# A change to a kernel

A Trainium2 kernel in raw Bass. Each change is traced through the code before it is run; then its result is given, and at the end why.

## The inputs

From the reference program:

~~~python
kernel_name = 'mk_flamingo_gated_d1_seqx_r4_8085e8'
~~~

The reference program's inputs, by name, type and shape:

~~~text
x: float32 [32, 100, 512]
ctx_1024: float32 [32, 361, 256]
g_xattn: float32 [1]
g_ffn: float32 [1]
L0_xattn_Wq: float32 [512, 2048]
L0_xattn_Wk: float32 [256, 2048]
L0_xattn_Wv: float32 [256, 2048]
L0_xattn_Wo: float32 [2048, 512]
L0_xattn_gq: float32 [128]
L0_xattn_gk: float32 [128]
L0_ffn_w_gate: float32 [2048, 512]
L0_ffn_w_up: float32 [2048, 512]
L0_ffn_w_down: float32 [512, 2048]
~~~

## The kernel

This version passes the check below. Parts that the changes do not touch are left out, as marked.

~~~python
import concourse.bass as bass
from concourse import mybir
from contextlib import ExitStack
F32 = mybir.dt.float32
BF16 = mybir.dt.bfloat16
ALU = mybir.AluOpType
ACT = mybir.ActivationFunctionType
AX_X = mybir.AxisListType.X
EPS = 1e-5
ROUND = 1.5 * 2.0 ** 23
QMAX = 127.0
def started(value):
    return not isinstance(value, int) or value > 0
def product(pe, out, w_hi, w_lo, m_hi, m_lo, first, last):
    pe.matmul(out, w_hi, m_hi, start=first, stop=False)
    pe.matmul(out, w_hi, m_lo, start=False, stop=False)
    return pe.matmul(out, w_lo, m_hi, start=False, stop=last)
def attention_block(nc, x, ctx, g_xattn, wq, wk, wv, wo, gq, gk, x1):
    B, SQ, DM = x.shape
    _, SK, DC = ctx.shape
    D = gq.shape[0]
    INNER = wq.shape[1]
    H = INNER // D
    P = 128
    PAIRS = B // 2
    QT = 2 * SQ
    G = 4
    NG = H // G
    UNITS = 2 * NG
    CM = DM // P
    CC = DC // P
    KVT = -(-SK // P)
    KV = [min(P, SK - t * P) for t in range(KVT)]
    SKP = SK + SK % 2
    SKF = KVT * P
    SQR = -(-SQ // 16) * 16
    NT = DM // P
    TWO = 2
    QD = G // TWO
    YB = NT // TWO
    PIECE = INNER // 2
# ... lines 42 to 73 left out
    def has_keys(u, last):
        return u + 2 < UNITS or not last
    def has_scores(u, last):
        return u + 1 < UNITS or not last
    def has_mixed(u, last):
        return u < UNITS or not last
    def more_queries(u, last):
        return u % 2 == 1 and ((u + 3) // 2 < NG or not last)
    AT_FIRST = {k: n for n, k in enumerate(shared_uses(True, False))}
    AT_LOOP = {k: n for n, k in enumerate(shared_uses(False, False))}
    AT_LAST = {k: n for n, k in enumerate(shared_uses(False, True))}
    USES = len(AT_LOOP)
    assert USES % 2 == 0
    def use(i, key):
        if isinstance(i, int) and i < 0:
            return AT_FIRST[key], AT_FIRST[key] % 2
        last = isinstance(i, int) and i == PAIRS - 1
        k = (AT_LAST if last else AT_LOOP)[key] + len(AT_FIRST)
        return i * USES + k, k % 2
    def unit(i, u):
        return i * UNITS + u
    def head(i, u, h):
        return i * (UNITS * G) + (u * G + h)
    def tile(i, u, t):
        return i * (UNITS * KVT) + (u * KVT + t)
    def keys_turned(i, u):
        return i * (UNITS // 2 * KVT * 16) + (u // 2 + 1) * (KVT * 16)
    def probs_turned(i, u):
        return i * (UNITS // 2 * 32) + (u // 2 + 1) * 32
    with ExitStack() as stack:
        def sb(name, shape, dt):
            return stack.enter_context(nc.sbuf_tensor(name, shape, dt))
        def sem(name):
            return stack.enter_context(nc.semaphore(name))
# ... lines 108 to 120 left out
        STAGES = len(slots)
# ... lines 122 to 126 left out
        ctxT_hi, ctxT_lo = sb("ctxT_hi", [P, 2, CC, SKP], BF16), sb("ctxT_lo", [P, 2, CC, SKP], BF16)
        xin = sb("xin", [SQ, 2, DM], F32)
        xT_hi, xT_lo = sb("xT_hi", [P, CM, QT], BF16), sb("xT_lo", [P, CM, QT], BF16)
        qT_hi, qT_lo = sb("qT_hi", [P, 2, G, QT], BF16), sb("qT_lo", [P, 2, G, QT], BF16)
# ... lines 131 to 133 left out
        yT = sb("yT", [P, NT, QT], F32)
        xres = sb("xres", [SQ, 2, DM], F32)
        ident, ones = sb("ident", [P, P], F32), sb("ones", [P, 2], F32)
        minus_half, zeros = sb("minus_half", [P, 2 * G], F32), sb("zeros", [P, P], BF16)
# ... lines 138 to 145 left out
        def bank(name):
            return stack.enter_context(nc.psum_tensor(name, [P, 512], F32))
# ... lines 148 to 157 left out
        x_in = [sem(f"x_in{b}") for b in range(2)]
        xres_in = [sem(f"xres_in{b}") for b in range(2)]
        x1_out = [sem(f"x1_out{b}") for b in range(2)]
        nat_hi_done, nat_ready = sem("nat_hi_done"), sem("nat_ready")
# ... lines 162 to 177 left out
        for w, hi, lo, n in ((wk, wk_hi, wk_lo, CC), (wq, wq_hi, wq_lo, CM), (wv, wv_hi, wv_lo, CC)):
# ... lines 179 to 181 left out
            if hi is wk_hi:
                WK_PIECES = len(pieces)
            if hi is wq_hi:
                WQ_PIECES = len(pieces)
        wo_heads = wo.rearrange("(h p) n -> p h n", p=P)
        PER = PIECE // DM
        for h in range(0, H, PER):
            pieces.append((wo_heads[:, h:h + PER, :], wo_hi[:, h:h + PER, :], wo_lo[:, h:h + PER, :]))
        def staged(n, like):
            s = slots[n % STAGES]
            return s if len(like.shape) == 2 else s.rearrange("p (h n) -> p h n", h=PER)
        block = stack.enter_context(nc.Block())
        @block.sync
        def _(sp):
# ... lines 196 to 198 left out
            def load_ctx(j, b):
                row = (j * 2 + b) * SK
                full = (KVT - 1) * P
                sp.dma_start(ctx_raw[:, b, 0:KVT - 1, :],
                             ctx_rows[bass.ds(row, full), :].rearrange("(t p) d -> p t d", p=P)
                             ).then_inc(ctx_in[b], 16)
                sp.dma_start(ctx_raw[0:KV[-1], b, KVT - 1, :],
                             ctx_rows[bass.ds(row + full, KV[-1]), :]).then_inc(ctx_in[b], 16)
            def load_x(j, b, dst, s):
                sp.dma_start(dst[:, b, :], x_rows[bass.ds((j * 2 + b) * SQ, SQ), :]).then_inc(s[b], 16)
            def store(i, b):
                sp.wait_ge(y_added, i * 2 + (b + 2))
                sp.dma_start(x1[bass.ds((i * 2 + b) * SQ, SQ), :], xres[:, b, :]).then_inc(x1_out[b], 16)
            def turn_keys(i, u, t):
                b, rows = u % 2, -(-KV[t] // 16) * 16
                sp.wait_ge(k_lo_done, tile(i, u, t) + 1)
                sp.sem_inc(sp_passed, 1)
                if t == 0 and started(unit(i, u) - 1):
                    sp.wait_ge(scored, head(i, u - 1, 0))
                    sp.sem_inc(sp_passed, 1)
                sp.dma_start_transpose(kT[:, b, :, :, t * P:t * P + rows].rearrange("p a h s -> p (a h) s"),
                                       ksplit[0:rows, t, :, :].rearrange("s a n -> s (a n)")).then_inc(kT_in[b], 16)
            def turn_probs(i, u, k):
                b = u % 2
                sp.wait_ge(p_lo_done, head(i, u, (k + 1) * TWO))
                sp.sem_inc(sp_passed, 1)
                sp.dma_start_transpose(pT[:, b, k, :, :, :, :].rearrange("p a h t q -> p (a h t) q"),
                                       psplit[:, k, :, :, :].rearrange("q a h s -> q (a h s)")
                                       ).then_inc(pT_in[b], 16)
            for b in range(2):
                load_ctx(0, b)
                load_x(0, b, xin, x_in)
            for n, (src, hi, lo) in enumerate(pieces):
                if n >= STAGES:
# ... lines 233 to 238 left out
            for b in range(2):
                load_x(0, b, xres, xres_in)
            turn_probs(-1, UNITS, 0), turn_probs(-1, UNITS, 1)
            turn_keys(-1, UNITS + 2, 0), turn_keys(-1, UNITS + 2, 1), turn_keys(-1, UNITS + 2, 2)
            turn_probs(-1, UNITS + 1, 0), turn_probs(-1, UNITS + 1, 1)
            def turn(i, u, last):
                if not last and u == 1:
                    for b in range(2):
                        sp.wait_ge(ctxT_hi_done, (i * 2 + b + 1) * CC)
                        sp.sem_inc(sp_passed, 1)
                        sp.wait_ge(nat_ready, (i * 2 + b + 1) * KVT)
                        sp.sem_inc(sp_passed, 1)
                        load_ctx(i + 1, b)
                        sp.wait_ge(xT_hi_done, i * 2 + b + 1)
                        load_x(i + 1, b, xin, x_in)
                if has_keys(u, last):
                    turn_keys(i, u + 2, 0), turn_keys(i, u + 2, 1), turn_keys(i, u + 2, 2)
                if has_scores(u, last):
                    turn_probs(i, u + 1, 0), turn_probs(i, u + 1, 1)
                if u == UNITS:
                    for b in range(2):
                        store(i, b)
                    if not last:
                        for b in range(2):
                            sp.wait_ge(x1_out[b], i * 16 + 16)
                            load_x(i + 1, b, xres, xres_in)
            with sp.Fori(0, PAIRS - 1) as i:
                for u in range(1, UNITS + 1):
                    turn(i, u, False)
            for u in range(1, UNITS + 1):
                turn(PAIRS - 1, u, True)
            for b in range(2):
                sp.wait_ge(x1_out[b], PAIRS * 16)
        @block.tensor
        def _(eng):
            pe = nc.tensor
            def shared_bank(i, key):
                n, k = use(i, key)
                if started(n - 1):
                    eng.wait_ge(shared_free, n - 1)
                return shared_ps[k]
            def keys(i, u, t):
                v = u % UNITS
                hg, b, n = v // 2, v % 2, tile(i, u, t)
                if t == 0 and v < 2:
                    first = isinstance(i, int) and i < 0
                    eng.wait_ge(shared_free, use(i if first or u >= UNITS else i - 1, ("ctx", b, CC - 1))[0] + 1)
                if started(n - 1):
# ... lines 287 to 293 left out
            def scores(i, u, h):
                v, n = u % UNITS, head(i, u, h)
                b, g = v % 2, v // 2 % 2
                if h == 0:
                    eng.wait_ge(kT_in[b], keys_turned(i, u))
                if started(n - 1):
                    eng.wait_ge(exp_done, n - 1)
                qs = slice(b * SQ, (b + 1) * SQ)
                product(pe, score_ps[h % 2][0:SQ, 0:SK], qT_hi[:, g, h, qs], qT_lo[:, g, h, qs],
                        kT[:, b, 0, h, 0:SK], kT[:, b, 1, h, 0:SK], True, True).then_inc(scored, 1)
            def mixed(i, u, c):
                v = u % UNITS
                b = v % 2
                ps = shared_bank(i, ("m", u, c))
                if c == 0:
                    eng.wait_ge(nat_ready, ((i + u // UNITS) * 2 + b + 1) * KVT)
                    eng.wait_ge(pT_in[b], probs_turned(i, u))
                for t in range(KVT):
                    cols, rows = slice(c * P, (c + 1) * P), slice(0, KV[t])
                    last = product(pe, ps[:, 0:G * SQ], nat_hi[rows, b, t, cols], nat_lo[rows, b, t, cols],
                                   pT[rows, b, :, 0, :, t, 0:SQ], pT[rows, b, :, 1, :, t, 0:SQ], t == 0, t == KVT - 1)
                last.then_inc(shared_done, 1)
            def turn_ctx(i, b, c):
                ps = shared_bank(i, ("ctx", b, c))
                if c == 0:
                    eng.wait_ge(ctx_in[b], (i + 2) * 32)
                for t in range(KVT):
                    last = pe.transpose(ps[:, t * P:t * P + KV[t]],
                                        ctx_raw[0:KV[t], b, t, c * P:(c + 1) * P], ident[0:KV[t], 0:KV[t]])
                last.then_inc(shared_done, 1)
            def turn_x(i, b):
                ps = shared_bank(i, ("x", b))
                eng.wait_ge(xhat_ready, (i + 1) * 2 + b + 1)
                for c in range(CM):
                    last = pe.transpose(ps[:, c * SQ:(c + 1) * SQ], xin[:, b, c * P:(c + 1) * P], ident[0:SQ, 0:SQ])
                last.then_inc(shared_done, 1)
            def queries(i, u, k):
                hg = (u + 3) // 2
                ps = shared_bank(i, ("q", u, k))
                if hg == NG and k == 0:
                    eng.wait_ge(shared_free, use(i, ("x", 1))[0] + 1)
                for j in range(TWO):
                    h = hg % NG * G + k * TWO + j
                    for c in range(CM):
                        last = product(pe, ps[:, j * QT:(j + 1) * QT], wq_hi[:, c, h * D:(h + 1) * D],
                                       wq_lo[:, c, h * D:(h + 1) * D], xT_hi[:, c, :], xT_lo[:, c, :],
                                       c == 0, c == CM - 1)
                last.then_inc(shared_done, 1)
            def query_squares(i, u):
                ps = shared_bank(i, ("qss", u))
                eng.wait_ge(q_sq_done, i * (NG * QD) + ((u + 3) // 2 + 1) * QD)
                for b in range(2):
                    for h in range(G):
                        last = pe.matmul(ps[0:SQ, b * G + h:b * G + h + 1], qsq[:, h, b * SQ:(b + 1) * SQ],
                                         ones[:, 0:1], start=True, stop=True)
                last.then_inc(shared_done, 1)
            def heads_out(i, u, k):
                hg = (u - 2) // 2
                ps = shared_bank(i, ("o", u, k))
                if k == 0:
                    eng.wait_ge(shared_free, use(i, ("m", u - 1, CC - 1))[0] + 1)
                for j in range(TWO):
                    h = k * TWO + j
                    cols = slice((hg * G + h) * D, (hg * G + h + 1) * D)
                    for c in range(CC):
                        last = product(pe, ps[:, j * QT:(j + 1) * QT], wv_hi[:, c, cols], wv_lo[:, c, cols],
                                       uT_hi[:, c, h, :], uT_lo[:, c, h, :], c == 0, c == CC - 1)
                last.then_inc(shared_done, 1)
            def project(i, u, m):
                hg = (u - 2) // 2
                out = y_ps[m // TWO][:, m % TWO * QT:(m % TWO + 1) * QT]
                if hg == 0 and m % TWO == 0:
                    eng.wait_ge(y_added, i * 2 + 1)
                    pe.matmul(y_ps[m // TWO][:, 0:TWO * QT], zeros[:, :], wk_hi[:, 0, 0:TWO * QT],
                              start=True, stop=False)
                for h in range(G):
                    if m == 0 and h % TWO == 0:
# ... lines 371 to 376 left out
            def turn_y(i, b):
                eng.wait_ge(y_free, (i + 1) * YB)
                for m in range(NT):
                    last = pe.transpose(y_ps[b][0:SQ, m * P:(m + 1) * P], yT[:, m, b * SQ:(b + 1) * SQ], ident[:, :])
                last.then_inc(y_turned, 1)
            def first_turn(i, u):
                keys(i, u + 2, 0), keys(i, u + 2, 1)
                scores(i, u + 1, 0), scores(i, u + 1, 1)
                keys(i, u + 2, 2)
                scores(i, u + 1, 2), scores(i, u + 1, 3)
                mixed(i, u, 0), mixed(i, u, 1)
            def two_turns(i, u, last):
                v = u + 1
                ku, su, qu = has_keys(u, last), has_scores(u, last), more_queries(u, last)
                kv, sv, mv = has_keys(v, last), has_scores(v, last), has_mixed(v, last)
                turn_b0 = turn_b1 = u == UNITS - 3 and not last
                new_x = u == UNITS - 5 and not last
                if ku:
                    keys(i, u + 2, 0), keys(i, u + 2, 1)
# ... lines 396 to 461 left out
            for u in range(1, UNITS, 2):
                two_turns(PAIRS - 1, u, True)
        @block.scalar
        def _(eng):
            act = nc.scalar
            def copy(out, in_):
                return act.activation(out, in_, ACT.Copy)
            def keys_square(i, u, t):
                eng.wait_ge(keys_done, tile(i, u, t) + 1)
                act.activation(ksq[0:KV[t], (u + t) % 2, :], keys_ps[(u + t) % 2][0:KV[t], :],
                               ACT.Square).then_inc(ksq_done, 1)
            def keys_hi(i, u, t):
                eng.wait_ge(khat_done, tile(i, u, t) + 1)
                if t == 0 and started(unit(i, u)):
                    eng.wait_ge(kT_in[1 - u % 2], keys_turned(i, u - 1))
                copy(ksplit[0:KV[t], t, 0, :], khat[0:KV[t], (u + t) % 2, :]).then_inc(k_hi_done, 1)
            def softmax_exp(i, u, h):
                v = u % UNITS
                b, r = v % 2, v % 2 * G + h
                eng.wait_ge(nbias_done, head(i, u, h) + 1)
                act.activation(prob[:, b, h, :], score_ps[h % 2][0:SQ, 0:SK], ACT.Exp, bias=nbias[:, b, h:h + 1],
                               scale=qrs[:, v // 2 % 2, r:r + 1], accum_out=den[:, b, h:h + 1]).then_inc(exp_done, 1)
            def probs_hi(i, u, h):
                b = u % 2
                if h == 0 and started(unit(i, u)):
                    eng.wait_ge(pT_in[1 - b], probs_turned(i, u - 1))
                eng.wait_ge(rden_done, head(i, u, h) + 1)
                act.activation(psplit[0:SQ, h // TWO, 0, h % TWO, 0:SK], prob[:, b, h, :], ACT.Copy,
                               scale=rden[:, b, h:h + 1]).then_inc(p_hi_done, 1)
            def mixed_hi(i, u, c):
                n, k = use(i, ("m", u, c))
                eng.wait_ge(shared_done, n + 1)
                copy(uT_hi[:, c, :, (u % 2) * SQ:(u % 2 + 1) * SQ],
                     shared_ps[k][:, 0:G * SQ].rearrange("p (h q) -> p h q", h=G)).then_inc(u_hi_done, 1)
            def turn_ctx_hi(i, b, c):
                n, k = use(i, ("ctx", b, c))
                eng.wait_ge(shared_done, n + 1)
                copy(ctxT_hi[:, b, c, 0:SK], shared_ps[k][:, 0:SK]).then_inc(ctxT_hi_done, 1)
            def turn_x_hi(i, b):
                n, k = use(i, ("x", b))
                eng.wait_ge(shared_done, n + 1)
                copy(xT_hi[:, :, b * SQ:(b + 1) * SQ],
                     shared_ps[k][:, 0:CM * SQ].rearrange("p (c q) -> p c q", c=CM)).then_inc(xT_hi_done, 1)
            def queries_square(i, u, k):
                n, p = use(i, ("q", u, k))
                eng.wait_ge(shared_done, n + 1)
                act.activation(qsq[:, k * TWO:(k + 1) * TWO, :],
                               shared_ps[p][:, 0:TWO * QT].rearrange("p (h q) -> p h q", h=TWO),
                               ACT.Square).then_inc(q_sq_done, 1)
            def queries_hi(i, u, k):
                n, p = use(i, ("q", u, k))
                g, heads = (u + 3) // 2 % 2, slice(k * TWO, (k + 1) * TWO)
                eng.wait_ge(shared_done, n + 1)
                ps = shared_ps[p][:, 0:TWO * QT].rearrange("p (h q) -> p h q", h=TWO)
                act.activation(qT_hi[:, g, heads, :], ps, ACT.Copy, scale=gqk[:, 0:1]).then_inc(q_hi_done, 1)
            def heads_out_hi(i, u, k):
                n, p = use(i, ("o", u, k))
                eng.wait_ge(shared_done, n + 1)
                copy(oT_hi[:, k * TWO:(k + 1) * TWO, :],
                     shared_ps[p][:, 0:TWO * QT].rearrange("p (h q) -> p h q", h=TWO)).then_inc(o_hi_done, 1)
            def first_turn(i, u):
                keys_square(i, u + 2, 0), keys_square(i, u + 2, 1), keys_hi(i, u + 2, 0)
                softmax_exp(i, u + 1, 0), softmax_exp(i, u + 1, 1)
                keys_square(i, u + 2, 2), keys_hi(i, u + 2, 1), keys_hi(i, u + 2, 2)
                probs_hi(i, u + 1, 0), softmax_exp(i, u + 1, 2), probs_hi(i, u + 1, 1), softmax_exp(i, u + 1, 3)
                mixed_hi(i, u, 0)
                probs_hi(i, u + 1, 2), probs_hi(i, u + 1, 3)
                mixed_hi(i, u, 1)
            def two_turns(i, u, last):
                v = u + 1
                ku, su, qu = has_keys(u, last), has_scores(u, last), more_queries(u, last)
                kv, sv, mv = has_keys(v, last), has_scores(v, last), has_mixed(v, last)
                turn_b0 = turn_b1 = u == UNITS - 3 and not last
                new_x = u == UNITS - 5 and not last
                if ku:
                    keys_square(i, u + 2, 0), keys_square(i, u + 2, 1)
# ... lines 538 to 609 left out
            def weights_hi(first, end):
                for n in range(first, end):
                    src, hi, lo = pieces[n]
                    eng.wait_ge(w_in[n % STAGES], 16 * (n // STAGES + 1))
                    copy(hi, staged(n, hi)).then_inc(w_hi_done, 1)
# ... lines 615 to 633 left out
            for u in range(1, UNITS, 2):
                two_turns(PAIRS - 1, u, True)
        @block.vector
        def _(eng):
            dve = nc.vector
            def low(out, in_, hi):
                return dve.tensor_tensor(out, in_, hi, ALU.subtract)
            def sum_keys(i, u, t):
                k = (u + t) % 2
                eng.wait_ge(ksq_done, tile(i, u, t) + 1)
                dve.tensor_reduce(kss[0:KV[t], k, :], ksq[0:KV[t], k, :].rearrange("p (h d) -> p h d", h=G),
                                  AX_X, ALU.add).then_inc(kss_done, 1)
            def scale_keys(i, u, t):
                k, n = (u + t) % 2, tile(i, u, t)
                eng.wait_ge(krs_done, n + 1)
                if started(n - 1):
                    eng.wait_ge(k_lo_done, n - 1)
                rs = krs[0:KV[t], k, :].unsqueeze(2).broadcast_to([KV[t], G, D])
                dve.tensor_tensor(khat[0:KV[t], k, :].rearrange("p (h d) -> p h d", h=G),
                                  keys_ps[k][0:KV[t], :].rearrange("p (h d) -> p h d", h=G),
                                  rs, ALU.mult).then_inc(khat_done, 1)
            def row_max(i, u, h):
                b = u % 2
                eng.wait_ge(scored, head(i, u, h) + 1)
                dve.tensor_reduce(nmax[:, b, h:h + 1], score_ps[h % 2][0:SQ, 0:SK], AX_X, ALU.max,
                                  negate=True).then_inc(nmax_done, 1)
            def row_bias(i, u, h):
                v = u % UNITS
                b, r = v % 2, v % 2 * G + h
                if h == 0:
                    eng.wait_ge(qrs_done, i * NG + u // 2 + 1)
                eng.wait_ge(nmax_done, head(i, u, h) + 1)
                dve.tensor_tensor(nbias[:, b, h:h + 1], nmax[:, b, h:h + 1], qrs[:, v // 2 % 2, r:r + 1],
                                  ALU.mult).then_inc(nbias_done, 1)
            def row_sum(i, u, h):
                b = u % 2
                eng.wait_ge(exp_done, head(i, u, h) + 1)
                dve.reciprocal(rden[:, b, h:h + 1], den[:, b, h:h + 1]).then_inc(rden_done, 1)
            def probs_lo(i, u, h):
                b = u % 2
                eng.wait_ge(p_hi_done, head(i, u, h) + 1)
                dve.scalar_tensor_tensor(out=psplit[0:SQ, h // TWO, 1, h % TWO, 0:SK], in0=prob[:, b, h, :],
                                         scalar=rden[:, b, h:h + 1], in1=psplit[0:SQ, h // TWO, 0, h % TWO, 0:SK],
                                         op0=ALU.mult, op1=ALU.subtract).then_inc(p_lo_done, 1)
            def mixed_lo(i, u, c):
                n, k = use(i, ("m", u, c))
                eng.wait_ge(u_hi_done, i * (UNITS * CC) + (u * CC + c + 1))
                cols = slice((u % 2) * SQ, (u % 2 + 1) * SQ)
                low(uT_lo[:, c, :, cols], shared_ps[k][:, 0:G * SQ].rearrange("p (h q) -> p h q", h=G),
                    uT_hi[:, c, :, cols]).then_inc(shared_free, 1)
            def turn_ctx_lo(i, b, c):
                n, k = use(i, ("ctx", b, c))
                eng.wait_ge(ctxT_hi_done, ((i + 1) * 2 + b) * CC + c + 1)
                low(ctxT_lo[:, b, c, 0:SK], shared_ps[k][:, 0:SK],
                    ctxT_hi[:, b, c, 0:SK]).then_inc(shared_free, 1)
            def turn_x_lo(i, b):
                n, k = use(i, ("x", b))
                eng.wait_ge(xT_hi_done, (i + 1) * 2 + b + 1)
                cols = slice(b * SQ, (b + 1) * SQ)
                low(xT_lo[:, :, cols], shared_ps[k][:, 0:CM * SQ].rearrange("p (c q) -> p c q", c=CM),
                    xT_hi[:, :, cols]).then_inc(shared_free, 1)
            def x_stats(i, b):
                eng.wait_ge(x_in[b], (i + 2) * 16)
                dve.bn_stats(ln_st[:, b, :], xin[:, b, :]).then_inc(ln_st_done, 1)
                eng.wait_ge(ln_st_done, (i + 1) * 2 + b + 1)
                eng.sem_inc(dve_passed, 1)
                dve.bn_aggr(ln_mv[:, b, :], ln_st[:, b, :]).then_inc(ln_mv_done, 1)
            def layernorm(i, b):
                eng.wait_ge(ln_rstd_done, (i + 1) * 2 + b + 1)
                dve.tensor_scalar(xin[:, b, :], xin[:, b, :], ln_mv[:, b, 0:1], ln_rstd[:, b:b + 1],
                                  ALU.subtract, ALU.mult).then_inc(xhat_ready, 1)
            def queries_lo(i, u, k):
                n, p = use(i, ("q", u, k))
                g, heads = (u + 3) // 2 % 2, slice(k * TWO, (k + 1) * TWO)
                eng.wait_ge(q_hi_done, i * (NG * QD) + ((u + 3) // 2 * QD + k + 1))
                dve.scalar_tensor_tensor(out=qT_lo[:, g, heads, :],
                                         in0=shared_ps[p][:, 0:TWO * QT].rearrange("p (h q) -> p h q", h=TWO),
                                         scalar=gqk[:, 0:1], in1=qT_hi[:, g, heads, :], op0=ALU.mult,
                                         op1=ALU.subtract).then_inc(shared_free, 1)
            def query_squares_out(i, u):
                n, k = use(i, ("qss", u))
                eng.wait_ge(shared_done, n + 1)
                if started(i * NG + (u + 3) // 2):
                    eng.wait_ge(qrs_done, i * NG + (u + 3) // 2)
                dve.tensor_scalar(qvar[:, :], shared_ps[k][0:SQ, 0:2 * G], D * EPS, None,
                                  ALU.add).then_inc(shared_free, 1)
            def heads_out_lo(i, u, k):
                n, p = use(i, ("o", u, k))
                eng.wait_ge(o_hi_done, i * (NG * QD) + ((u - 2) // 2 * QD + k + 1))
                low(oT_lo[:, k * TWO:(k + 1) * TWO, :],
                    shared_ps[p][:, 0:TWO * QT].rearrange("p (h q) -> p h q", h=TWO),
                    oT_hi[:, k * TWO:(k + 1) * TWO, :]).then_inc(shared_free, 1)
            def project_out(i, k):
                eng.wait_ge(y_done, i * YB + k + 1)
                dve.tensor_copy(yT[:, k * TWO:(k + 1) * TWO, :],
                                y_ps[k][:, 0:TWO * QT].rearrange("p (h q) -> p h q", h=TWO)).then_inc(y_free, 1)
            def residual(i, b):
                eng.wait_ge(y_turned, i * 2 + (b + 1))
                eng.wait_ge(xres_in[b], i * 16 + 16)
                dve.scalar_tensor_tensor(out=xres[:, b, :], in0=y_ps[b][0:SQ, :], scalar=gate[0:SQ, 0:1],
                                         in1=xres[:, b, :], op0=ALU.mult,
                                         op1=ALU.add).then_inc(y_added, 1)
            def first_turn(i, u):
                sum_keys(i, u + 2, 0), scale_keys(i, u + 2, 0), sum_keys(i, u + 2, 1)
                for h in range(2):
                    row_max(i, u + 1, h), row_bias(i, u + 1, h)
                scale_keys(i, u + 2, 1), sum_keys(i, u + 2, 2), row_sum(i, u + 1, 0), scale_keys(i, u + 2, 2)
                row_max(i, u + 1, 2), row_max(i, u + 1, 3), row_bias(i, u + 1, 2), row_sum(i, u + 1, 1)
                probs_lo(i, u + 1, 0), row_bias(i, u + 1, 3)
                probs_lo(i, u + 1, 1), row_sum(i, u + 1, 2)
                mixed_lo(i, u, 0)
                row_sum(i, u + 1, 3), probs_lo(i, u + 1, 2)
                mixed_lo(i, u, 1)
                probs_lo(i, u + 1, 3)
            def two_turns(i, u, last):
                v = u + 1
                ku, su, qu = has_keys(u, last), has_scores(u, last), more_queries(u, last)
                kv, sv, mv = has_keys(v, last), has_scores(v, last), has_mixed(v, last)
                turn_b0 = turn_b1 = u == UNITS - 3 and not last
                new_x = u == UNITS - 5 and not last
                if ku:
                    sum_keys(i, u + 2, 0), scale_keys(i, u + 2, 0), sum_keys(i, u + 2, 1)
# ... lines 756 to 799 left out
                if turn_b1:
                    turn_ctx_lo(i, 1, 0), turn_ctx_lo(i, 1, 1)
                if u == 1 and not last:
                    x_stats(i, 0)
                if sv:
# ... lines 805 to 818 left out
                if mv:
                    mixed_lo(i, v, 0)
                if u == 1 and not last:
                    x_stats(i, 1)
                if sv:
# ... lines 824 to 828 left out
                if v == UNITS:
                    residual(i, 0), residual(i, 1)
            eng.sem_inc(y_added, 1)
            x_stats(-1, 0), x_stats(-1, 1)
            layernorm(-1, 0), layernorm(-1, 1)
# ... lines 834 to 838 left out
            def weights_lo(first, end):
                for n in range(first, end):
                    src, hi, lo = pieces[n]
                    eng.wait_ge(w_hi_done, n + 1)
                    low(lo, staged(n, hi), hi).then_inc(w_lo_done, 1)
# ... lines 844 to 865 left out
            for u in range(1, UNITS, 2):
                two_turns(PAIRS - 1, u, True)
        @block.gpsimd
        def _(eng):
            pool = nc.gpsimd
            def key_scale(i, u, t):
                k, n = (u + t) % 2, tile(i, u, t)
                eng.wait_ge(kss_done, n + 1)
                eng.sem_inc(pool_passed, 1)
                pool.tensor_scalar(kvar[0:KV[t], k, :], kss[0:KV[t], k, :], 1.0 / D, EPS,
                                   ALU.mult, ALU.add).then_inc(kvar_done, 1)
                eng.wait_ge(kvar_done, n + 1)
                pool.tensor_tensor(krs[0:KV[t], k, :], kvar[0:KV[t], k, :], minus_half[0:KV[t], 0:G],
                                   ALU.pow).then_inc(krs_done, 1)
            def keys_lo(i, u, t):
                eng.wait_ge(k_hi_done, tile(i, u, t) + 1)
                pool.tensor_tensor(ksplit[0:KV[t], t, 1, :], khat[0:KV[t], (u + t) % 2, :], ksplit[0:KV[t], t, 0, :],
                                   ALU.subtract).then_inc(k_lo_done, 1)
            def query_scale(i, u):
                n, k = use(i, ("qss", u))
                eng.wait_ge(shared_free, n + 1)
                pool.tensor_tensor(qrs[:, (u + 3) // 2 % 2, :], qvar[:, :], minus_half[0:SQ, 0:2 * G],
                                   ALU.pow).then_inc(qrs_done, 1)
            def deviation(i, b):
                n = (i + 1) * 2 + b + 1
                eng.wait_ge(ln_mv_done, n)
                eng.sem_inc(pool_passed, 1)
                pool.tensor_scalar(ln_var[:, b:b + 1], ln_mv[:, b, 1:2], EPS, None,
                                   ALU.add).then_inc(ln_var_done, 1)
                eng.wait_ge(ln_var_done, n)
                pool.tensor_tensor(ln_rstd[:, b:b + 1], ln_var[:, b:b + 1], minus_half[0:SQ, 0:1],
                                   ALU.pow).then_inc(ln_rstd_done, 1)
            def split_ctx(i, b, t):
                if t == 0:
                    eng.wait_ge(ctx_in[b], (i + 2) * 32)
                    eng.sem_inc(pool_passed, 1)
                    if not (isinstance(i, int) and i < 0):
                        eng.wait_ge(shared_done, use(i, ("m", UNITS - 2 + b, CC - 1))[0] + 1)
                        eng.sem_inc(pool_passed, 1)
                raw = ctx_raw[0:KV[t], b, t, :]
                pool.tensor_copy(nat_hi[0:KV[t], b, t, :], raw).then_inc(nat_hi_done, 1)
                eng.wait_ge(nat_hi_done, ((i + 1) * 2 + b) * KVT + t + 1)
                pool.tensor_tensor(nat_lo[0:KV[t], b, t, :], raw, nat_hi[0:KV[t], b, t, :],
                                          ALU.subtract).then_inc(nat_ready, 1)
            def first_turn(i, u):
                key_scale(i, u + 2, 0), key_scale(i, u + 2, 1), keys_lo(i, u + 2, 0)
                key_scale(i, u + 2, 2), keys_lo(i, u + 2, 1), keys_lo(i, u + 2, 2)
            def two_turns(i, u, last):
                v = u + 1
                ku, kv, qu = has_keys(u, last), has_keys(v, last), more_queries(u, last)
                new_ctx = v == UNITS and not last
                if new_ctx:
                    split_ctx(i, 0, 0), split_ctx(i, 0, 1)
                if ku:
                    key_scale(i, u + 2, 0)
                if u == UNITS - 5 and not last:
                    deviation(i, 1)
                if ku:
# ... lines 924 to 931 left out
                if kv:
                    key_scale(i, v + 2, 1), keys_lo(i, v + 2, 0), key_scale(i, v + 2, 2)
                if u == 1 and not last:
                    deviation(i, 0)
                if kv:
# ... lines 937 to 949 left out
            eng.wait_ge(consts_ready, 4)
            eng.sem_inc(consts_ready, 1)
            deviation(-1, 0), deviation(-1, 1)
            for b in range(2):
# ... lines 954 to 964 left out
            for u in range(1, UNITS, 2):
                two_turns(PAIRS - 1, u, True)
def ffn_block(nc, x1, g_ffn, w_gate, w_up, w_down, out):
    TOK, DM = x1.shape
    F = w_gate.shape[0]
    P = 128
    TILES = TOK // P
    CM, FT = DM // P, F // P
    CH = 512
    FC = F // CH
    OB = CH // P
    HB = 2 * OB
    HG = FT // HB
    HALF = HB * P
    AC = 4
    WIDE = FT * DM
    assert TOK % P == 0 and TILES % 2 == 1 and TILES > 3 and HG == 2
    TURNS = (TILES - 3) // 2
    with ExitStack() as stack:
        def sb(name, shape, dt):
            return stack.enter_context(nc.sbuf_tensor(name, shape, dt))
        def sem(name):
            return stack.enter_context(nc.semaphore(name))
# ... lines 988 to 996 left out
        gdown = sb("gdown", [P, 1], F32)
        xin, xres = sb("xin2", [P, 2, DM], F32), sb("xres2", [P, 2, DM], F32)
        xq = sb("xq", [P, DM], F32)
        xqb = sb("xqb", [P, DM], BF16)
# ... lines 1001 to 1010 left out
        def bank(name, dt=F32):
            return stack.enter_context(nc.psum_tensor(name, [P, 2048 // mybir.dt.size(dt)], dt))
# ... lines 1013 to 1016 left out
        pool_passed, dve_passed, sp_passed = sem("pool2_passed"), sem("dve2_passed"), sem("sp2_passed")
        w_in = [sem(f"wf_in{n}") for n in range(6)]
        abs_done, total_done, wtot_done, wscale_done, winv_done, gdown_done = (
            sem(n) for n in ("abs_done", "total_done", "wtot_done", "wscale_done", "winv_done", "gdown_done"))
        clipped, tern, w_turned, w_ready = sem("clipped"), sem("tern"), sem("w_turned"), sem("w_ready")
        xin_in, xres_in, out_done = ([sem(f"{n}{k}") for k in range(2)] for n in ("xin2_in", "xres2_in", "out_done"))
        st_done, mv_done, var_done, rstd_done, xhat_done = (
            sem(n) for n in ("st_done", "mv_done", "var_done", "rstd_done", "xhat2_done"))
        xmax_done, xstep_done, xinv_done, gus_done, xq_done, xq_cast = (
            sem(n) for n in ("xmax_done", "xstep_done", "xinv_done", "gus_done", "xq_done", "xq_cast"))
        xqT_in = [sem(f"xqT_in{s}") for s in range(2)]
        gate_done, up_done, sil_done, hid_done = (sem(n) for n in ("gate_done", "up_done", "sil_done", "hid_done"))
        hmaxs_done, hmax_done, hstep_done, hinv_done, ds_done, hq_done, hq_cast = (
            sem(n) for n in ("hmaxs_done", "hmax_done", "hstep_done", "hinv_done", "ds_done", "hq_done", "hq_cast"))
        down_done, res_done = (sem(n) for n in ("down_done", "res_done"))
        hT_in = [[sem(f"hT_in{s}{a}") for a in range(2)] for s in range(2)]
        def steps(eng, step):
            with eng.Fori(0, TURNS) as j:
                for s in range(2):
                    step(j * 2 + s, s, True, True)
            for t in range(2 * TURNS, TILES):
                step(t, t % 2, t + 1 < TILES, t + 2 < TILES)
        block = stack.enter_context(nc.Block())
        @block.sync
        def _(sp):
            sp.dma_start(gate[:, 0:1], g_ffn.partition_broadcast(P)).then_inc(small_in, 16)
            def load(t, s, dst, done):
                sp.dma_start(dst[:, s, :], x1[bass.ds(t * P, P), :]).then_inc(done[s], 16)
            def turn_hidden(t, s):
                for a in range(2):
                    sp.wait_ge(hq_cast, t * 2 + (a + 1))
                    sp.sem_inc(sp_passed, 1)
                    sp.dma_start_transpose(hT[:, s, a * HB:(a + 1) * HB, :],
                                           hq[:, s, a * HALF:(a + 1) * HALF]).then_inc(hT_in[s][a], 16)
            def turn_x(t, s):
                sp.wait_ge(xq_cast, t + 1)
                sp.sem_inc(sp_passed, 1)
                sp.dma_start_transpose(xqT[:, s, :, :], xqb[:, :]).then_inc(xqT_in[s], 16)
            def step(t, s, ahead1, ahead2):
                if ahead2 and not (isinstance(t, int) and t + 3 >= TILES):
                    sp.wait_ge(xq_done, t + 2)
                    load(t + 3, 1 - s, xin, xin_in)
                if ahead2:
                    turn_x(t + 2, s)
                if ahead1:
                    turn_hidden(t + 1, 1 - s)
                sp.wait_ge(res_done, t + 2)
                sp.dma_start(out[bass.ds(t * P, P), :], xres[:, s, :]).then_inc(out_done[s], 16)
                if ahead2:
                    sp.wait_ge(out_done[s], (t - s) * 8 + 16)
                    load(t + 2, s, xres, xres_in)
            for w, src in enumerate((w_gate, w_up, w_down)):
                tiles = src.rearrange("(t p) n -> p t n", p=P)
                half = raw[w].shape[1] // 2
                for a in range(2):
                    rows = slice(a * half, (a + 1) * half)
                    sp.dma_start(raw[w][:, rows, :], tiles[:, rows, :]).then_inc(w_in[2 * w + a], 16)
                if w == 0:
                    for t in range(2):
                        load(t, t, xin, xin_in), load(t, t, xres, xres_in)
            sp.wait_ge(xq_done, 1)
            load(2, 0, xin, xin_in)
            turn_x(0, 0)
            turn_x(1, 1)
            turn_hidden(0, 0)
            steps(sp, step)
            sp.wait_ge(out_done[0], (TILES + 1) // 2 * 16)
            sp.wait_ge(out_done[1], TILES // 2 * 16)
        @block.gpsimd
        def _(eng):
            pool = nc.gpsimd
            pool.memset(ident[:, :], 0.0).then_inc(ident_zero, 1)
            pool.memset(ones[:, :], 1.0).then_inc(consts_ready, 1)
            pool.memset(minus_half[:, :], -0.5).then_inc(consts_ready, 1)
            eng.wait_ge(ident_zero, 1)
            pool.affine_select(out=ident[:, :], in_=ident[:, :], compare_op=ALU.not_equal, fill=1.0, base=0,
                               pattern=[[-1, P]], channel_multiplier=1).then_inc(consts_ready, 1)
            def deviation(t):
                eng.wait_ge(mv_done, t + 1)
                eng.sem_inc(pool_passed, 1)
                pool.tensor_scalar(var[:, :], mv[:, 1:2], EPS, None, ALU.add).then_inc(var_done, 1)
                eng.wait_ge(var_done, t + 1)
                pool.tensor_tensor(rstd[:, :], var[:, :], minus_half[:, :], ALU.pow).then_inc(rstd_done, 1)
            def step(t, s, ahead1, ahead2):
                if ahead2 and not (isinstance(t, int) and t + 3 >= TILES):
                    deviation(t + 3)
            deviation(0), deviation(1), deviation(2)
            steps(eng, step)
        @block.tensor
        def _(eng):
            pe = nc.tensor
            eng.wait_ge(consts_ready, 3)
            def total(w):
                cols = slice(w * AC, (w + 1) * AC)
                eng.wait_ge(abs_done, (w + 1) * AC)
                if w > 0:
                    eng.wait_ge(wtot_done, w)
                pe.matmul(down_ps[0][:, cols], ones[:, :], asum[:, cols], start=True, stop=True).then_inc(total_done, 1)
            total(0), total(1)
            n = 0
            for w in range(3):
                if w == 1:
                    total(2)
                eng.wait_ge(tern, w + 1)
                for a in range(CM if w < 2 else FT):
                    for o in range(0, FT if w < 2 else CM, OB):
                        if started(n - 1):
                            eng.wait_ge(w_ready, n - 1)
                        for k in range(OB):
                            last = pe.transpose(gate_ps[n % 2][:, k * P:(k + 1) * P],
                                                raw[w][:, o + k, a * P:(a + 1) * P], ident[:, :])
                        last.then_inc(w_turned, 1)
                        n += 1
            def gate_up(t, s):
                eng.wait_ge(xqT_in[s], (t - s) * 8 + 16)
                for f in range(FC):
                    for w, ps, free, done in ((gT, gate_ps, sil_done, gate_done), (uT, up_ps, hid_done, up_done)):
                        if started(t * FC + (f - 1)):
                            eng.wait_ge(free, t * FC + (f - 1))
                        for c in range(CM):
                            last = pe.matmul(ps[f % 2][:, :], xqT[:, s, c, :], w[:, c, f * CH:(f + 1) * CH],
                                             start=c == 0, stop=c == CM - 1)
                        last.then_inc(done, 1)
            def down(t, s):
                eng.wait_ge(res_done, t + 1)
                for f in range(FT):
                    if f % HB == 0:
                        eng.wait_ge(hT_in[s][f // HB], (t - s) * 8 + 16)
                    last = pe.matmul(down_ps[s][:, :], hT[:, s, f, :], dT[:, f, :], start=f == 0, stop=f == FT - 1)
                last.then_inc(down_done, 1)
            def step(t, s, ahead1, ahead2):
                if ahead1:
                    gate_up(t + 1, 1 - s)
                down(t, s)
            eng.wait_ge(w_ready, 3 * WIDE // CH)
            gate_up(0, 0)
            steps(eng, step)
        @block.scalar
        def _(eng):
            act = nc.scalar
            eng.wait_ge(small_in, 16)
            act.activation(gate[:, 1:2], gate[:, 0:1], ACT.Tanh).then_inc(gate_ready, 1)
            piece = WIDE // AC
            def abs_sums(w):
                for a in range(AC):
                    k = w * AC + a
                    if a % (AC // 2) == 0:
                        eng.wait_ge(w_in[2 * w + a // (AC // 2)], 16)
                    if started(k - 1):
                        eng.wait_ge(abs_done, k - 1)
                    act.activation(hid[:, k % 2, 0:piece], flat[w][:, a * piece:(a + 1) * piece], ACT.Abs,
                                   accum_out=asum[:, k:k + 1]).then_inc(abs_done, 1)
            abs_sums(0), abs_sums(1)
            n = 0
            for w in range(3):
                if w == 1:
                    abs_sums(2)
                for a in range(CM if w < 2 else FT):
                    for o in range(0, FT if w < 2 else CM, OB):
                        eng.wait_ge(w_turned, n + 1)
                        dst = (gT, uT, dT)[w][:, a, o * P:(o + OB) * P]
                        act.activation(dst, gate_ps[n % 2][:, :], ACT.Copy, bias=-ROUND).then_inc(w_ready, 1)
                        n += 1
            def cast_x(t, s, before):
                eng.wait_ge(xq_done, t + 1)
                if before:
                    eng.wait_ge(xqT_in[1 - s], (t - 1 - (1 - s)) * 8 + 16)
                act.activation(xqb[:, :], xq[:, :], ACT.Copy, bias=-ROUND).then_inc(xq_cast, 1)
            def gate_up(t, s):
                eng.wait_ge(gus_done, t + 1)
                for f in range(FC):
                    eng.wait_ge(gate_done, t * FC + (f + 1))
                    if started(t * FC + (f - 1)):
                        eng.wait_ge(hid_done, t * FC + (f - 1))
                    act.activation(sil[:, f % 2, :], gate_ps[f % 2][:, :], ACT.Silu,
                                   scale=gus[:, s, 0:1]).then_inc(sil_done, 1)
            def cast_hidden(t, s):
                eng.wait_ge(hinv_done, t + 1)
                for a in range(2):
                    cols = slice(a * HALF, (a + 1) * HALF)
                    act.activation(hid[:, s, cols], hid[:, s, cols], ACT.Copy, bias=ROUND,
                                   scale=hinv[:, s:s + 1]).then_inc(hq_done, 1)
                    eng.wait_ge(hq_done, t * 2 + (a + 1))
                    act.activation(hq[:, s, cols], hid[:, s, cols], ACT.Copy, bias=-ROUND).then_inc(hq_cast, 1)
            def step(t, s, ahead1, ahead2):
                if ahead1:
                    gate_up(t + 1, 1 - s)
                if ahead2:
                    cast_x(t + 2, s, True)
                if ahead1:
                    cast_hidden(t + 1, 1 - s)
            cast_x(0, 0, False)
            cast_x(1, 1, True)
            gate_up(0, 0)
            cast_hidden(0, 0)
            steps(eng, step)
        @block.vector
        def _(eng):
            dve = nc.vector
            def x_stats(t, s):
                eng.wait_ge(xin_in[s], (t - s) * 8 + 16)
                dve.bn_stats(st[:, :], xin[:, s, :]).then_inc(st_done, 1)
                eng.wait_ge(st_done, t + 1)
                eng.sem_inc(dve_passed, 1)
                dve.bn_aggr(mv[:, :], st[:, :]).then_inc(mv_done, 1)
            def x_quant(t, s):
                eng.wait_ge(rstd_done, t + 1)
                dve.tensor_scalar(xin[:, s, :], xin[:, s, :], mv[:, 0:1], rstd[:, 0:1],
                                  ALU.subtract, ALU.mult).then_inc(xhat_done, 1)
                eng.wait_ge(xhat_done, t + 1)
                dve.tensor_reduce(xmax[:, :], xin[:, s, :], AX_X, ALU.max,
                                  apply_absolute_value=True).then_inc(xmax_done, 1)
                eng.wait_ge(xmax_done, t + 1)
                dve.tensor_scalar(xstep[:, :], xmax[:, :], EPS, 1.0 / QMAX, ALU.max, ALU.mult).then_inc(xstep_done, 1)
                eng.wait_ge(xstep_done, t + 1)
                dve.reciprocal(xinv[:, :], xstep[:, :]).then_inc(xinv_done, 1)
                dve.tensor_scalar(gus[:, s, :], wscale[:, 0:2], xstep[:, 0:1], None, ALU.mult).then_inc(gus_done, 1)
                eng.wait_ge(xinv_done, t + 1)
                if started(t):
                    eng.wait_ge(xq_cast, t)
                dve.tensor_scalar(xq[:, :], xin[:, s, :], xinv[:, 0:1], ROUND, ALU.mult, ALU.add).then_inc(xq_done, 1)
            def hidden(t, s):
                eng.wait_ge(gus_done, t + 1)
                for f in range(FC):
                    cols = slice(f * CH, (f + 1) * CH)
                    eng.wait_ge(up_done, t * FC + (f + 1))
                    eng.wait_ge(sil_done, t * FC + (f + 1))
                    dve.scalar_tensor_tensor(out=hid[:, s, cols], in0=up_ps[f % 2][:, :], scalar=gus[:, s, 1:2],
                                             in1=sil[:, f % 2, :], op0=ALU.mult, op1=ALU.mult).then_inc(hid_done, 1)
                    eng.wait_ge(hid_done, t * FC + (f + 1))
                    dve.tensor_reduce(hmaxs[:, f:f + 1], hid[:, s, cols], AX_X, ALU.max,
                                      apply_absolute_value=True).then_inc(hmaxs_done, 1)
            def hidden_quant(t, s):
                eng.wait_ge(hmaxs_done, (t + 1) * FC)
                dve.tensor_reduce(hmax[:, :], hmaxs[:, :], AX_X, ALU.max).then_inc(hmax_done, 1)
                eng.wait_ge(hmax_done, t + 1)
                dve.tensor_scalar(hstep[:, :], hmax[:, :], EPS, 1.0 / QMAX, ALU.max, ALU.mult).then_inc(hstep_done, 1)
                eng.wait_ge(hstep_done, t + 1)
                dve.reciprocal(hinv[:, s:s + 1], hstep[:, :]).then_inc(hinv_done, 1)
                dve.tensor_scalar(ds[:, s:s + 1], hstep[:, :], gdown[:, 0:1], None, ALU.mult).then_inc(ds_done, 1)
            def residual(t, s):
                eng.wait_ge(down_done, t + 1)
                eng.wait_ge(ds_done, t + 1)
                eng.wait_ge(xres_in[s], (t - s) * 8 + 16)
                dve.scalar_tensor_tensor(out=xres[:, s, :], in0=down_ps[s][:, :], scalar=ds[:, s:s + 1],
                                         in1=xres[:, s, :], op0=ALU.mult, op1=ALU.add).then_inc(res_done, 1)
            def step(t, s, ahead1, ahead2):
                if ahead2:
                    x_quant(t + 2, s)
                if ahead1:
                    hidden(t + 1, 1 - s)
                    hidden_quant(t + 1, 1 - s)
                if ahead2 and not (isinstance(t, int) and t + 3 >= TILES):
                    x_stats(t + 3, 1 - s)
                residual(t, s)
# ... lines 1272 to 1302 left out
def build(nc, x, ctx, g_xattn, g_ffn, wq, wk, wv, wo, gq, gk, w_gate, w_up, w_down, out):
    B, SQ, DM = x.shape
    x1 = nc.dram_tensor("x1_rows", [B * SQ, DM], F32, kind="Internal").ap()
    attention_block(nc, x, ctx, g_xattn, wq, wk, wv, wo, gq, gk, x1)
    ffn_block(nc, x1, g_ffn, w_gate, w_up, w_down, out.rearrange("b s d -> (b s) d"))
_INS = ["x", "ctx_1024", "g_xattn", "g_ffn", "L0_xattn_Wq", "L0_xattn_Wk", "L0_xattn_Wv", "L0_xattn_Wo",
        "L0_xattn_gq", "L0_xattn_gk", "L0_ffn_w_gate", "L0_ffn_w_up", "L0_ffn_w_down"]
def kernel(**inputs):
# ... lines 1311 to 1315 left out
    for name in _INS:
        a = np.ascontiguousarray(inputs[name])
        arrays[f"in_{name}"] = a
        args.append(nc.dram_tensor(f"in_{name}", a.shape, mybir.dt.from_np(a.dtype), kind="ExternalInput").ap())
    out = nc.dram_tensor("out", inputs["x"].shape, F32, kind="ExternalOutput").ap()
# ... lines 1321 to 1324 left out
~~~

## The check

Each version is built for the chip and then run in the instruction-level simulator with its race detector on. The run must end, and the outputs must be finite and agree with the reference within bounds. A version can fail by a data race, a semaphore race, a deadlock, NaN or inf, wrong values, a read of memory that it has not written, or a refusal by the build. The simulator fills memory that was never written with NaN and refuses most reads of bytes that still belong to an earlier tile.

## Change 1, to the kernel above

~~~diff
--- before.py
+++ after.py
@@ -1053,18 +1053,18 @@
                 sp.sem_inc(sp_passed, 1)
                 sp.dma_start_transpose(xqT[:, s, :, :], xqb[:, :]).then_inc(xqT_in[s], 16)
             def step(t, s, ahead1, ahead2):
-                if ahead2 and not (isinstance(t, int) and t + 3 >= TILES):
-                    sp.wait_ge(xq_done, t + 2)
-                    load(t + 3, 1 - s, xin, xin_in)
                 if ahead2:
                     turn_x(t + 2, s)
+                    if not (isinstance(t, int) and t + 3 >= TILES):
+                        sp.wait_ge(xq_done, t + 2)
+                        load(t + 3, 1 - s, xin, xin_in)
                 if ahead1:
                     turn_hidden(t + 1, 1 - s)
+                    sp.wait_ge(out_done[1 - s], (t - s) * 8 + 16)
+                    load(t + 1, 1 - s, xres, xres_in)
                 sp.wait_ge(res_done, t + 2)
                 sp.dma_start(out[bass.ds(t * P, P), :], xres[:, s, :]).then_inc(out_done[s], 16)
-                if ahead2:
-                    sp.wait_ge(out_done[s], (t - s) * 8 + 16)
-                    load(t + 2, s, xres, xres_in)
+            sp.sem_inc(out_done[1], 16)
             for w, src in enumerate((w_gate, w_up, w_down)):
                 tiles = src.rearrange("(t p) n -> p t n", p=P)
                 half = raw[w].shape[1] // 2
@@ -1073,7 +1073,8 @@
                     sp.dma_start(raw[w][:, rows, :], tiles[:, rows, :]).then_inc(w_in[2 * w + a], 16)
                 if w == 0:
                     for t in range(2):
-                        load(t, t, xin, xin_in), load(t, t, xres, xres_in)
+                        load(t, t, xin, xin_in)
+                    load(0, 0, xres, xres_in)
             sp.wait_ge(xq_done, 1)
             load(2, 0, xin, xin_in)
             turn_x(0, 0)
@@ -1081,7 +1082,7 @@
             turn_hidden(0, 0)
             steps(sp, step)
             sp.wait_ge(out_done[0], (TILES + 1) // 2 * 16)
-            sp.wait_ge(out_done[1], TILES // 2 * 16)
+            sp.wait_ge(out_done[1], TILES // 2 * 16 + 16)
         @block.gpsimd
         def _(eng):
             pool = nc.gpsimd
@@ -1177,14 +1178,16 @@
                         dst = (gT, uT, dT)[w][:, a, o * P:(o + OB) * P]
                         act.activation(dst, gate_ps[n % 2][:, :], ACT.Copy, bias=-ROUND).then_inc(w_ready, 1)
                         n += 1
-            def cast_x(t, s, before):
+            def cast_x(t, s, before=True):
                 eng.wait_ge(xq_done, t + 1)
                 if before:
                     eng.wait_ge(xqT_in[1 - s], (t - 1 - (1 - s)) * 8 + 16)
                 act.activation(xqb[:, :], xq[:, :], ACT.Copy, bias=-ROUND).then_inc(xq_cast, 1)
-            def gate_up(t, s):
+            def gate_up(t, s, next_x):
                 eng.wait_ge(gus_done, t + 1)
                 for f in range(FC):
+                    if f == 2 and next_x:
+                        cast_x(t + 1, 1 - s)
                     eng.wait_ge(gate_done, t * FC + (f + 1))
                     if started(t * FC + (f - 1)):
                         eng.wait_ge(hid_done, t * FC + (f - 1))
@@ -1200,14 +1203,10 @@
                     act.activation(hq[:, s, cols], hid[:, s, cols], ACT.Copy, bias=-ROUND).then_inc(hq_cast, 1)
             def step(t, s, ahead1, ahead2):
                 if ahead1:
-                    gate_up(t + 1, 1 - s)
-                if ahead2:
-                    cast_x(t + 2, s, True)
-                if ahead1:
+                    gate_up(t + 1, 1 - s, ahead2)
                     cast_hidden(t + 1, 1 - s)
             cast_x(0, 0, False)
-            cast_x(1, 1, True)
-            gate_up(0, 0)
+            gate_up(0, 0, True)
             cast_hidden(0, 0)
             steps(eng, step)
         @block.vector
~~~

### Trace

1. The diff, in order.
- SP `step`: the xin load for t+3 moves behind `turn_x(t + 2, s)`. The xres load for t+1 now sits in step t after `turn_hidden`, on slot 1-s, behind a wait on `out_done[1 - s]`. The old load of xres for t+2 goes.
- SP prologue: `sp.sem_inc(out_done[1], 16)` is new, and only `load(0, 0, xres, xres_in)` remains for xres.
- SP end: the last wait on `out_done[1]` grows by 16.
- ScalarE: `cast_x` moves from after `gate_up` to inside it at `f == 2`. In the prologue `cast_x(1, 1, True)` becomes part of `gate_up(0, 0, True)`.

2. Values on `out_done`.
- t=0, s=0: the wait is `out_done[1] >= 16`, met by the seed, and tile 1 goes to unused slot 1.
- t=1, s=1: (1-1)*8+16 = 16 on `out_done[0]`, met by the store of tile 0; tile 2 goes to slot 0.
- t=2, s=0: 2*8+16 = 32 on `out_done[1]`, which is the seed plus the store of tile 1.
- t=3: 32 on `out_done[0]`, stores 0 and 2.
- t=TILES-2 (odd, s=1): (TILES-3)*8+16 on `out_done[0]`. Slot 0 has had (TILES-3)/2+1 stores, the same number.
- The last wait on slot 1 is TILES//2*16+16, stores plus seed.
Every value agrees.

3. Can different increments meet one of these waits? The seed is an SP instruction ahead of every wait and store on that queue. The store of tile 1 is issued after step 0's wait. Store t on slot s is issued only after step t-1 waited for the full count of store t-2 on that slot, so one store per semaphore is in flight. That meets the Trainium skill's DMA page, which warns that two DMAs in flight on one semaphore can fill each other's count. The same page says a DMA's semaphore must be 0 at first DMA use, and `out_done[1]` stands at 16 when store 1 is issued. The increment itself is a multiple of 16 and all waits include it, so the arithmetic holds. Whether a checker objects to a seeded DMA semaphore is not settled by the page; this stays as a residual risk.

4. Is xres overwritten early, or read before it is filled? `load(t + 1, 1 - s, ...)` writes the slot that residual t-1 wrote and store t-1 read. Store t-1 was issued after `sp.wait_ge(res_done, t + 1)`, and its completion is what the new wait demands. Residual t waits `xres_in[s] >= (t - s) * 8 + 16`: tile 0 gives 16 on slot 0, tile 1 gives 16 on slot 1 from step 0, tile 2 gives 32 on slot 0 from step 1. Each tile is loaded exactly once, the last in step TILES-2.

5. The xin load. Slot (t+3)%2 = 1-s held tile t+1, and `sp.wait_ge(xq_done, t + 2)` still stands; `xq_done` is on the last instruction of `x_quant` and the last to read xin. The guard on t+3 stays inside `ahead2`, so step TILES-3 loads nothing.

6. `cast_x` inside `gate_up`: arguments. FT = HG*HB = 2*8 = 16, so F = 2048 and FC = 4; `f == 2` occurs. The prologue makes `cast_x(1, 1)`, waiting `xqT_in[0] >= 16`. Step t calls `gate_up(t + 1, 1 - s, ahead2)`, hence `cast_x(t + 2, s)`, the same tile and slot as before; at t=0 it waits `xqT_in[1] >= 16`, from `turn_x(1, 1)`. At t=TILES-2 `ahead2` is false and no cast is made. Casts 0 to TILES-1 occur once each, in order. `xqb` is rewritten only after the transpose of the preceding tile has landed.

7. Does the earlier cast let `turn_x(t + 2, s)` overwrite xqT slot s while TensorE reads it for tile t? The transpose waits `xq_cast >= t + 3`. Cast t+2 follows the f=1 Silu of tile t+1, which waited `gate_done >= (t+1)*4 + 2`. The Trainium skill's TensorE page states that matmuls start and complete in program order, so both gate and up products of tile t are finished by then. PE waits for xqT of tile t are likewise past, so the next increment on `xqT_in[s]` cannot confuse them.

8. Deadlock at the start? SP goes: `load(2, 0)`, `turn_x(0, 0)`, `turn_x(1, 1)`. The latter waits for cast 1, which now comes after the f=0 and f=1 Silus of tile 0. Those need `gate_done` 1 and 2, which need `xqT_in[0]` and weights only; for f=1, `started(0)` is false, so no `hid_done` wait. Cast 1 needs `xq_done >= 2`. The VectorE prologue is left out, but the code before the change placed cast 1 before every Silu of tile 0 and passed, so `x_quant(1)` cannot stand behind `hidden(0)`. Were some Vector wait on cast 1 to precede `hidden(0)`, the cast still would not depend on `hidden(0)`, since f=2's `hid_done` wait comes after it. No cycle.

9. Deadlock in a middle trip? VectorE step t begins with `x_quant(t+2)`, needing `xq_cast >= t + 2`, given in ScalarE's step t-1. Its statistics need xin t+2, loaded by SP in step t-1 after `turn_x(t + 1)`, whose cast is in the f=2 place of `gate_up(t)`. That cast needs `x_quant(t+1)`, at the head of VectorE step t-1, ahead of `hidden(t)`. The Silus f=0,1 before it need `hid_done` at most t*4, all of tile t-1. `x_stats(t+2)` is after `hidden(t)`, and SP needs nothing of it to reach that load. `turn_hidden(t + 1)` then needs `hinv` for t+1, which precedes `x_stats(t+3)`. The chain always goes backwards in time.

10. Is the xres load late enough to block? Residual t+1 runs in VectorE step t+1; its load is issued in SP step t before the wait on `res_done >= t + 2`. That wait concerns residual t, whose load was in step t-1. Tile 0's is in the prologue. It closes.

11. Other buffers around the moved cast. `xq` is rewritten by `x_quant(t+2)` only after `xq_cast >= t + 2`. `gus[:, s]` is rewritten after `hidden(t)` on VectorE; `hidden(t)` waited every `sil_done` of tile t, and its own reads end in `hid_done`, which the reduction waits for. `hq` and `hT` still rest on `hinv_done`, `hq_cast` and `down_done`, none altered. SP alone issues transposes, so no second transposing stream appears.

12. Weighing. No allocation, shape or operand form is new. The riskiest access is the earlier transpose into xqT, closed by `eng.wait_ge(gate_done, t * FC + (f + 1))` at f=1; the seeded `out_done[1]` is the only unclosed doubt, and its counts balance. The forecast is that the version runs through with correct values.

Verdict before the run: it passes the check (chance of passing: 88 in 100).

### Result

The version passed the check.

## Why change 1 passed

A near version failed with a data race:

~~~text
RaceCondition: Single-core race (core 0)
READ(xres2) without proper synchronization with prior op WRITE(xres2) that updates xres2_in1 to 208, but this READ only waited on xres2_in1 >= 192. The prior op is SDMA packets on HWDGE queue of SP (qSPDynamicHW) engines 0,1,2,3,4,5,6,7,8,9,10,11,12,13,14,15 (#978 on engine 0).
Prior Instruction I-5894 :  SP DMACopy wait:S[out_done1]>=176 out=[dt.float32@xres2_set+512:[[1024, 128], [1, 512]]] in=[dt.float32@x1_rows_set+1507328:[[512, 128], [1, 512]]] queue=qSPDynamicHW mode=Copy oob_is_err=True cce_op=AluOpType.bypass single_packet=False ant_dge_precooked=True  update:S[xres2_in1]+=16
[cut]
~~~

From that version to this one:

~~~diff
--- before.py
+++ after.py
@@ -1061,9 +1061,9 @@
                 if ahead1:
                     turn_hidden(t + 1, 1 - s)
-                    if not (isinstance(t, int) and t == 0):
-                        sp.wait_ge(out_done[1 - s], (t - 1 - (1 - s)) * 8 + 16)
-                        load(t + 1, 1 - s, xres, xres_in)
+                    sp.wait_ge(out_done[1 - s], (t - s) * 8 + 16)
+                    load(t + 1, 1 - s, xres, xres_in)
                 sp.wait_ge(res_done, t + 2)
                 sp.dma_start(out[bass.ds(t * P, P), :], xres[:, s, :]).then_inc(out_done[s], 16)
+            sp.sem_inc(out_done[1], 16)
             for w, src in enumerate((w_gate, w_up, w_down)):
                 tiles = src.rearrange("(t p) n -> p t n", p=P)
@@ -1074,5 +1074,6 @@
                 if w == 0:
                     for t in range(2):
-                        load(t, t, xin, xin_in), load(t, t, xres, xres_in)
+                        load(t, t, xin, xin_in)
+                    load(0, 0, xres, xres_in)
             sp.wait_ge(xq_done, 1)
             load(2, 0, xin, xin_in)
@@ -1082,5 +1083,5 @@
             steps(sp, step)
             sp.wait_ge(out_done[0], (TILES + 1) // 2 * 16)
-            sp.wait_ge(out_done[1], TILES // 2 * 16)
+            sp.wait_ge(out_done[1], TILES // 2 * 16 + 16)
         @block.gpsimd
         def _(eng):
~~~

The easiest break is one load too many on `xres_in[1]`. Residual t waits `(t - s) * 8 + 16`, which is right only if each tile is loaded into xres once (a rule from the code).

Here `load(0, 0, xres, xres_in)` is the only prologue load into xres. Tile 1 comes once, in step 0, where the wait of 16 on `out_done[1]` is met by `sp.sem_inc(out_done[1], 16)`.

The near version loaded tile 1 in the prologue and tried to skip it in step 0 with `isinstance(t, int) and t == 0`. Step 0 runs inside `eng.Fori(0, TURNS)`, where t is `j * 2 + s`, not an int, so the guard never fires. The wait there is (0-1-1)*8+16 = 0, so tile 1 is loaded twice and `xres_in[1]` runs 16 high.

The message fits. The source offset 1507328 is 23 * 65536, hence tile 23, and `out_done1` >= 176 is (22-2)*8+16. Tile 23 is the twelfth odd tile, so its residual waits 192, yet its load brings the count to 208. The reader, likely `residual` on VectorE, can pass before that load lands. Why the report names tile 23 and no earlier tile is not shown.

The trace in hindsight. The forecast was right. Step 4 decided it: each tile is loaded exactly once, so 16 and 32 on `xres_in` mean the right loads; the near version breaks exactly that. Step 2's values (16, 16, 32, 32, and (TILES-3)*8+16 against (TILES-3)/2+1 stores) recount correctly.

Step 8 omits that the Silus also wait `gus_done` >= 1, which `x_quant(0)` gives; the conclusion stands. It infers the unseen VectorE prologue's order from the earlier pass, soundly.

The result settles step 3's open door for the checker: a seeded `out_done[1]` is accepted. The Trainium skill's DMA page still says a DMA semaphore must be 0 at first use; on a chip, not run.

To carry over. When a load moves between a prologue and a step run under `Fori`, count increments per semaphore against the reader's wait, and check that an `isinstance(t, int)` guard can fire on the trip it is meant for.
